# A change to a kernel

A Trainium2 kernel in raw Bass. Each change is traced through the code before it is run; then its result is given, and at the end why.

## The inputs

The reference program's inputs, by name, type and shape:

~~~text
x: float32 [128, 128, 128]
adj: float32 [128, 128]
L0_gnn_edge_bias: float32 [128, 128]
L0_gnn_gate_weight: float32 [128, 1]
L0_gnn_bias_gate: float32 [128, 1]
L0_gnn_out_edge_bias: float32 [128, 128]
L0_gnn_out_gate_weight: float32 [128, 1]
L0_gnn_out_bias_gate: float32 [128, 1]
L0_gnn_loop_gate: float32 [128, 1]
L1_gnn_Wg0: float32 [128, 128]
L1_gnn_bg0: float32 [128]
L1_gnn_Wg1: float32 [128, 128]
L1_gnn_bg1: float32 [128]
L1_gnn_Wih: float32 [4, 512, 128]
L1_gnn_Whh: float32 [4, 512, 128]
L1_gnn_bih: float32 [4, 512]
L1_gnn_bhh: float32 [4, 512]
L2_gnn_W1: float32 [256, 128]
L2_gnn_b1: float32 [256]
L2_gnn_g1: float32 [256]
L2_gnn_be1: float32 [256]
L2_gnn_W2: float32 [128, 256]
L2_gnn_b2: float32 [128]
L2_gnn_g2: float32 [128]
L2_gnn_be2: float32 [128]
L3_gnn_W: float32 [128, 384]
~~~

## The kernel

This version passes the check below. Parts that the changes do not touch are left out, as marked.

~~~python
from contextlib import ExitStack
import concourse.bass as bass
from concourse import mybir
F32 = mybir.dt.float32
ALU = mybir.AluOpType
ACT = mybir.ActivationFunctionType
AX = mybir.AxisListType.X
B, N, D = 128, 128, 128
GB = 4
S = 2
NIT = B // (GB * S)
NG = B // GB
C = GB * N
H1 = 2
NH, HD = 4, 32
EPS = 1e-5
MASKED = -3.0e38
MAXW = 4
GI, GF, GG, GO = range(4)
class Steps:
    def __init__(self, *names):
        self.at = {n: k + 1 for k, n in enumerate(names)}
        self.total = len(names)
    def done(self, it, name):
        return it * self.total + (self.total + self.at[name])
    def done_before(self, it, name):
        return it * self.total + self.at[name]
UNITS = [(1, 0, N, 0, GB // 2), (1, 0, N, GB // 2, GB // 2)]
UNITS += [(p, j, N // p, 0, GB) for p in range(2, MAXW + 1) for j in range(p)]
NU = len(UNITS)
PRE_PE = Steps("gates", "in", "out", "x1t", "xw0", "ax0", "xw1", "ax1")
PRE_DVE = Steps("gates", "in", "acc_in", "out", "acc_out", "y", "stats", "aggr", "x1", "xw0", "xw1")
PRE_ACT = Steps("gates", "loop", "x1t", "h1", "h2")
PRE_POOL = Steps("veps", "rstd")
CELL_PE = Steps(*[f"{u}{x}" for u in range(NU) for x in ("ig", "fo")])
CELL_ACT = Steps(*[f"{u}{x}" for u in range(NU) for x in (("i", "g", "o", "t") if UNITS[u][1] == 0 else ("i", "g", "f", "o", "t"))])
CELL_DVE = Steps(*[f"{u}{x}" for u in range(NU) for x in (("c", "h") if UNITS[u][1] == 0 else ("ig", "fc", "c", "h"))])
POST_PE = Steps("hT", "agg", "w1a", "w1b")
POST_DVE = Steps("y", "stats", "aggr", "x2", "bna", "bnb")
POST_ACT = Steps("agg")
POST_POOL = Steps("veps", "rstd")
KEEP = Steps("keep")
MLP_PE = Steps("w1a", "w1b", "w2")
MLP_ACT = Steps("h0", "h1", "out")
MLP_DVE = Steps("bn")
FILL = {
    0: [("post", 0, "hT"), ("pre", 0, "gates")], 1: [("post", 1, "hT"), ("pre", 1, "gates")],
    2: [("pre", 0, "in"), ("post", 0, "stats")], 3: [("pre", 0, "acc_in"), ("pre", 1, "in"), ("keep", 0, "keep")],
    4: [("pre", 0, "out"), ("pre", 1, "acc_in"), ("keep", 1, "keep")], 5: [("post", 1, "stats"), ("pre", 1, "out")],
    6: [("pre", 0, "y")], 7: [("pre", 1, "y")],
    8: [("pre", 0, "stats"), ("post", 0, "x2")], 9: [("pre", 1, "stats"), ("post", 1, "x2")],
    10: [("pre", 0, "x1"), ("post", 0, "agg")], 11: [("pre", 1, "x1"), ("post", 1, "agg")],
    12: [("pre", 0, "x1t"), ("post", 0, "w1a")], 13: [("pre", 1, "x1t"), ("post", 1, "w1a")],
    14: [("pre", 0, "xw0"), ("post", 0, "w1b")], 15: [("pre", 1, "xw0")], 16: [("pre", 0, "ax0"), ("post", 1, "w1b")],
    17: [("pre", 1, "ax0")], 18: [("pre", 0, "xw1")], 19: [("pre", 1, "xw1")], 20: [("pre", 0, "ax1")],
    21: [("pre", 1, "ax1")],
}
SHIFT = {"pre": 1, "keep": 0, "post": -1}
IN_PE, IN_ACT = Steps("zt"), Steps("z")
IN_DVE, IN_POOL = Steps("y", "stats", "aggr", "x3"), Steps("veps", "rstd")
QKV_PE, QKV_ACT = Steps("x3t", "k", "q", "v"), Steps("x3t", "k", "q", "v")
ATT_PE = Steps("sc0", "sc1", "sc2", "pt0", "sc3", "pt1", "pv0", "pt2", "pv1", "pt3", "pv2", "pv3")
ATT_ACT = Steps("exp0", "exp1", "pt0", "exp2", "pt1", "exp3", "pt2", "pt3")
ATT_DVE = Steps("m0", "max0", "m1", "max1", "m2", "max2", "m3", "max3")
ATT_POOL = Steps("sub0", "sub1", "sub2", "sub3")
SAVE_ACT = Steps("x3k")
OUT_DVE, OUT_POOL, OUT_ACT = Steps("rec", "att", "stats", "aggr"), Steps("y", "veps", "rstd", "mr", "shift"), Steps("out")
def exists(it):
    return not isinstance(it, int) or 0 <= it < NIT
def over(eng, body, ahead=1):
    for it in range(-ahead, 1):
        body(it)
    with eng.Fori(1, NIT - ahead) as it:
        body(it)
    for it in range(NIT - ahead, NIT + 1):
        body(it)
def build(nc, t, out):
    x2_dram = nc.dram_tensor("x2_dram", (N, B, D), F32, kind="Internal").ap()
    with ExitStack() as top:
        def sb(name, shape, ctx=top):
            return ctx.enter_context(nc.sbuf_tensor(name, shape, F32))
        def sem(name, ctx=top):
            return ctx.enter_context(nc.semaphore(name))
        def flat(ap):
            return ap.rearrange("p a b -> p (a b)")
        bank = [top.enter_context(nc.psum_tensor(f"bank{k}", [128, 512], F32)) for k in range(8)]
# ... lines 87 to 90 left out
        w1T = sb("w1T", [128, H1 * 128])
        w2T = sb("w2T", [128, H1, 128])
        w3 = sb("w3", [128, 3 * D])
# ... lines 94 to 96 left out
        bn1_par = sb("bn1_par", [128, 3, H1])
        bn2_par = sb("bn2_par", [128, 3])
        carrier = sem("carrier")
        consts_in = sem("consts_in")
        def settle(eng):
            eng.sem_inc(carrier, 1)
        with ExitStack() as one:
            def sb1(name, shape):
                return sb(name, shape, one)
            adj, adjT = sb1("adj", [128, 128]), sb1("adjT", [128, 128])
            w_inT, w_outT = sb1("w_inT", [128, 128]), sb1("w_outT", [128, 128])
            a_hatT = sb1("a_hatT", [128, 128])
            eb, oeb = sb1("eb", [128, 128]), sb1("oeb", [128, 128])
            gate_w, gate_b = sb1("gate_w", [128, 3]), sb1("gate_b", [128, 3])
            wg0, wg1 = sb1("wg0", [128, 128]), sb1("wg1", [128, 128])
            bg0, bg1 = sb1("bg0", [128, 128]), sb1("bg1", [128, 128])
            wihT, whhT = sb1("wihT", [128, MAXW, 512]), sb1("whhT", [128, MAXW, 512])
            bih, bhh, b_cell = (sb1(n, [128, MAXW * 4]) for n in ("bih", "bhh", "b_cell"))
            deg = sb1("deg", [128, 8])
            x_t = [sb1(f"x_t{s}", [128, GB, D]) for s in range(S)]
            x_f = [sb1(f"x_f{s}", [128, GB, N]) for s in range(S)]
            gz, sg = ([sb1(f"{n}{s}", [128, GB, 3]) for s in range(S)] for n in ("gz", "sg"))
            y1 = [sb1(f"y1_{s}", [128, GB, D]) for s in range(S)]
            x1 = [sb1(f"x1_{s}", [128, GB, D]) for s in range(S)]
            x1k = [sb1(f"x1k{s}", [128, GB, D]) for s in range(S)]
            x1T, xw, h1T, u_in, u_out = ([sb1(f"{n}{s}", [128, GB, D]) for s in range(S)] for n in ("x1T", "xw", "h1T", "u_in", "u_out"))
            hT = [sb1(f"hT{s}", [128, GB, N]) for s in range(S)]
            seq = [sb1(f"seq{s}", [128, GB, N]) for s in range(S)]
            hid = [sb1(f"hid{s}", [128, 256]) for s in range(S)]
# ... lines 126 to 136 left out
            with ExitStack() as zero:
                pool_set, dve_set, dve_link, pe_set = (sem(n, zero) for n in ("pool_set", "dve_set", "dve_link", "pe_set"))
                tmp, tmp2, origin, an = (sb(n, [128, 128], zero) for n in ("tmp", "tmp2", "origin", "an"))
                with nc.Block() as block:
                    loads = [(adj, t["adj"]), (adjT, t["adjT"]), (eb, t["eb"]), (oeb, t["oeb"]), (gate_w, t["gate_w"]),
                             (wg0, t["wg0"]), (wg1, t["wg1"]), (bg0, t["bg0"].partition_broadcast(128)),
                             (bg1, t["bg1"].partition_broadcast(128)), (wihT, t["wihT"]), (whhT, t["whhT"]),
                             (bih, t["bih"]), (bhh, t["bhh"]), (w1T, t["w1T"]), (w2T, t["w2T"]), (w3, t["w3"]),
                             (bn1_par, t["bn1"]), (bn2_par, t["bn2"])]
                    @block.sync
                    def _(sp):
                        for dst, src in loads:
                            sp.dma_start(dst[:], src).then_inc(consts_in, 16)
                        sp.dma_start(gate_b[:, 0:2], t["gate_b"]).then_inc(consts_in, 16)
                        sp.wait_ge(consts_in, 16 * (len(loads) + 1))
                    @block.gpsimd
                    def _(pool):
                        pool.memset(ident[:], 0.0).then_inc(pool_set, 1)
                        pool.memset(minus_half[:], -0.5).then_inc(pool_set, 1)
                        pool.wait_ge(pool_set, 2)
                        pool.affine_select(out=ident[:], in_=ident[:], compare_op=ALU.not_equal, fill=1.0, base=0,
                                           pattern=[[-1, 128]], channel_multiplier=1).then_inc(pool_set, 1)
                        pool.memset(gate_b[:, 2:3], 0.0).then_inc(pool_set, 1)
                        pool.wait_ge(dve_set, 11)
                        pool.tensor_tensor(deg[:, 4:5], deg[:, 3:4], minus_half[:, 0:1], ALU.pow).then_inc(pool_set, 1)
                    @block.vector
                    def _(dve):
                        done = [0]
                        def step(ins):
                            done[0] += 1
                            ins.then_inc(dve_set, 1)
                            dve.wait_ge(dve_set, done[0])
                        dve.wait_ge(consts_in, 16 * (len(loads) + 1))
                        dve.wait_ge(pool_set, 3)
                        step(nc.vector.tensor_scalar(tmp[:], adjT[:], 0.0, None, ALU.is_gt))
                        step(nc.vector.scalar_tensor_tensor(tmp2[:], adjT[:], 0.0, tmp[:], ALU.min, ALU.add))
# ... lines 173 to 180 left out
                        nc.vector.reduce_sum(deg[:, 1:2], tmp[:], AX)
                        nc.vector.reduce_sum(deg[:, 2:3], tmp2[:], AX).then_inc(dve_link, 1)
                        dve.wait_ge(dve_link, 1)
                        nc.vector.tensor_tensor(deg[:, 5:6], deg[:, 1:2], deg[:, 2:3], ALU.subtract).then_inc(dve_link, 1)
                        dve.wait_ge(dve_link, 2)
                        step(nc.vector.tensor_tensor(deg[:, 3:4], deg[:, 0:1], deg[:, 5:6], ALU.add))
                        step(nc.vector.tensor_scalar(mask[:], adj[:], 0.0, MASKED, ALU.is_equal, ALU.mult))
                        step(nc.vector.tensor_tensor(b_cell[:], bih[:], bhh[:], ALU.add))
                        dve.wait_ge(pool_set, 5)
                        step(nc.vector.tensor_scalar(tmp[:], ident[:], deg[:, 4:5], None, ALU.mult))
                        dve.wait_ge(pe_set, 1)
                        step(nc.vector.tensor_scalar(a_hatT[:], bank[0][:, 0:128], deg[:, 4:5], None, ALU.mult))
                    @block.tensor
                    def _(pe):
                        pe.wait_ge(dve_set, 14)
                        pe.matmul(bank[0][:, 0:128], an[:], tmp[:], start=True, stop=True).then_inc(pe_set, 1)
            x_in = [sem(f"x_in{s}", one) for s in range(S)]
            x2_out = [sem(f"x2_out{s}", one) for s in range(S)]
            agg_out = [sem(f"agg_out{s}", one) for s in range(S)]
            pre_pe, pre_act, pre_dve, pre_pool, keep_pool, cell_pe, cell_act, cell_dve, post_pe, post_act, post_dve, post_pool = (
# ... lines 201 to 203 left out
            PB = [bank[0], bank[1]]
            QB = [bank[2], bank[3]]
            PT, QT = [tile[0], tile[1]], [tile[2], tile[3]]
            GATE = [[bank[4], bank[5]], [bank[6], bank[7]]]
            def group(it, s):
                return bass.ds(it * (S * GB) + s * GB, GB)
            def body_of(unit, piece):
                def body(it):
                    def fill(k):
                        for stage, s, name in FILL[k]:
                            if exists(it + SHIFT[stage]):
                                piece(stage, it + SHIFT[stage], s, name)
                    for u in range(NU):
                        for s in range(S):
                            k = S * u + s
                            if exists(it):
                                unit(it, s, u, lambda k=k: fill(k))
                            else:
                                fill(k)
                return body
            with nc.Block() as block:
                @block.sync
                def _(sp):
                    for s in range(S):
                        sp.sem_inc(x2_out[s], 16)
                        sp.sem_inc(agg_out[s], 16)
                    def body(it):
                        if exists(it - 1):
                            for s in range(S):
                                sp.wait_ge(post_dve[s], POST_DVE.done(it - 1, "x2"))
                                settle(sp)
                                sp.dma_start(x2_dram[:, group(it - 1, s), :], x2[s][:]).then_inc(x2_out[s], 16)
                                sp.wait_ge(post_act[s], POST_ACT.done(it - 1, "agg"))
                                settle(sp)
                                sp.dma_start(agg_all[:, group(it - 1, s), :], agg[s][:]).then_inc(agg_out[s], 16)
                        if exists(it + 2):
                            for s in range(S):
                                sp.wait_ge(pre_dve[s], PRE_DVE.done_before(it + 2, "y"))
                                settle(sp)
                                sp.wait_ge(pre_pe[s], PRE_PE.done_before(it + 2, "gates"))
                                settle(sp)
                                sp.dma_start(x_t[s][:], t["x_t"][:, group(it + 2, s), :]).then_inc(x_in[s], 16)
                                sp.dma_start(x_f[s][:], t["x_f"][:, group(it + 2, s), :]).then_inc(x_in[s], 16)
                    for it in (-2, -1, 0):
                        body(it)
                    with sp.Fori(1, NIT - 2) as it:
                        body(it)
                    for it in (NIT - 2, NIT - 1, NIT):
                        body(it)
                    for s in range(S):
                        sp.wait_ge(agg_out[s], 16 * NIT + 16)
                        sp.wait_ge(x2_out[s], 16 * NIT + 16)
                @block.tensor
                def _(pe):
                    for s in range(S):
                        pe.sem_inc(pre_pe[s], PRE_PE.total)
                        pe.sem_inc(cell_pe[s], CELL_PE.total)
                        pe.sem_inc(post_pe[s], POST_PE.total)
                    def per_graph(dst, stationary, moving, transpose=False):
                        for b in range(GB):
                            if transpose:
                                last = pe.transpose(dst[:, b, :], stationary[:, b, :], ident[:])
                            else:
                                last = pe.matmul(dst[:, b, :], stationary[:, b, :], moving, start=True, stop=True)
                        return last
                    def pre(it, s, name):
                        if name == "gates":
                            pe.wait_ge(pre_act[s], PRE_ACT.done_before(it, "h2"))
                            pe.wait_ge(x_in[s], it * 32 + 32)
                            for b in range(GB):
                                last = pe.matmul(PB[s][:, 3 * b:3 * b + 3], x_f[s][:, b, :], gate_w[:], start=True, stop=True)
                            last.then_inc(pre_pe[s], 1)
                        elif name == "in":
                            pe.wait_ge(pre_dve[s], PRE_DVE.done(it, "gates"))
                            pe.matmul(PB[s][:], w_inT[:], flat(x_t[s][:]), start=True, stop=True).then_inc(pre_pe[s], 1)
                        elif name == "out":
                            pe.wait_ge(pre_dve[s], PRE_DVE.done(it, "in"))
                            pe.matmul(PB[s][:], w_outT[:], flat(x_t[s][:]), start=True, stop=True).then_inc(pre_pe[s], 1)
                        elif name == "x1t":
                            pe.wait_ge(pre_dve[s], PRE_DVE.done(it, "x1"))
                            per_graph(PT[s], x1[s], None, True).then_inc(pre_pe[s], 1)
                        elif name == "xw0":
                            pe.wait_ge(pre_act[s], PRE_ACT.done(it, "x1t"))
                            per_graph(PT[s], x1T[s], wg0[:]).then_inc(pre_pe[s], 1)
                        elif name == "ax0":
                            pe.wait_ge(pre_dve[s], PRE_DVE.done(it, "xw0"))
                            per_graph(PT[s], xw[s], adjT[:]).then_inc(pre_pe[s], 1)
                        elif name == "xw1":
                            pe.wait_ge(pre_act[s], PRE_ACT.done(it, "h1"))
                            per_graph(PT[s], h1T[s], wg1[:]).then_inc(pre_pe[s], 1)
                        elif name == "ax1":
                            pe.wait_ge(pre_dve[s], PRE_DVE.done(it, "xw1"))
                            per_graph(PT[s], xw[s], adjT[:]).then_inc(pre_pe[s], 1)
                    def cell(it, s, u, inside):
                        p, j, nw, b0, nb = UNITS[u]
                        n = nw * nb
# ... lines 300 to 332 left out
                    def post(it, s, name):
# ... lines 334 to 340 left out
                        elif name == "w1a":
                            pe.wait_ge(post_act[s], POST_ACT.done(it, "agg"))
                            pe.matmul(QB[s][:], w1T[:, 0:128], flat(agg[s][:]), start=True, stop=True).then_inc(post_pe[s], 1)
                        elif name == "w1b":
                            pe.wait_ge(post_dve[s], POST_DVE.done(it, "bna"))
                            pe.matmul(QB[s][:], w1T[:, 128:256], flat(agg[s][:]), start=True, stop=True).then_inc(post_pe[s], 1)
                    def piece(stage, it, s, name):
                        if stage != "keep":
                            (pre if stage == "pre" else post)(it, s, name)
                    over(pe, body_of(cell, piece))
                @block.scalar
                def _(act):
                    for s in range(S):
                        act.sem_inc(pre_act[s], PRE_ACT.total)
                        act.sem_inc(cell_act[s], CELL_ACT.total)
                        act.sem_inc(post_act[s], POST_ACT.total)
                    def piece(stage, it, s, name):
                        if name == "gates":
                            act.wait_ge(pre_dve[s], PRE_DVE.done(it, "gates"))
                            act.activation(sg[s][:], gz[s][:], ACT.Sigmoid).then_inc(pre_act[s], 1)
                        elif name == "in":
                            act.wait_ge(pre_act[s], PRE_ACT.done(it, "gates"))
                            for b in range(GB):
                                last = act.activation(y1[s][:, b, :], x_t[s][:, b, :], ACT.Copy, scale=sg[s][:, b, 2:3])
                            last.then_inc(pre_act[s], 1)
                        elif name == "x1t":
                            act.wait_ge(pre_pe[s], PRE_PE.done(it, "x1t"))
                            act.activation(x1T[s][:], PT[s], ACT.Copy).then_inc(pre_act[s], 1)
                        elif name == "ax0":
                            act.wait_ge(pre_pe[s], PRE_PE.done(it, "ax0"))
                            act.activation(h1T[s][:], PT[s], ACT.Relu).then_inc(pre_act[s], 1)
                        elif name == "ax1":
                            act.wait_ge(pre_pe[s], PRE_PE.done(it, "ax1"))
                            act.activation(hT[s][:], PT[s], ACT.Relu).then_inc(pre_act[s], 1)
                        elif name == "agg":
                            act.wait_ge(agg_out[s], it * 16 + 16)
                            act.wait_ge(post_pe[s], POST_PE.done(it, "agg"))
                            act.activation(agg[s][:], QT[s], ACT.Copy).then_inc(post_act[s], 1)
                    def cell(it, s, u, inside):
                        p, j, nw, b0, nb = UNITS[u]
                        n = nw * nb
# ... lines 382 to 402 left out
                def _(dve):
# ... lines 404 to 407 left out
                    def pre(it, s, name):
                        def own(step):
                            dve.wait_ge(pre_dve[s], PRE_DVE.done(it, step))
                        def wide(m):
                            return m[:].unsqueeze(1).broadcast_to([128, GB, m.shape[-1]])
                        if name == "gates":
                            dve.wait_ge(pre_pe[s], PRE_PE.done(it, "gates"))
                            dve.tensor_tensor(gz[s][:], PB[s][:, 0:3 * GB].rearrange("p (b g) -> p b g", g=3), wide(gate_b),
                                              ALU.add).then_inc(pre_dve[s], 1)
                        elif name == "in":
                            dve.wait_ge(pre_pe[s], PRE_PE.done(it, "in"))
                            dve.tensor_tensor(u_in[s][:], PT[s], wide(eb), ALU.add).then_inc(pre_dve[s], 1)
                        elif name == "out":
                            dve.wait_ge(pre_pe[s], PRE_PE.done(it, "out"))
                            dve.tensor_tensor(u_out[s][:], PT[s], wide(oeb), ALU.add).then_inc(pre_dve[s], 1)
                        elif name == "acc_in":
                            own("in")
                            dve.wait_ge(pre_act[s], PRE_ACT.done(it, "loop"))
                            for b in range(GB):
                                last = dve.scalar_tensor_tensor(y1[s][:, b, :], u_in[s][:, b, :], sg[s][:, b, 0:1],
                                                                y1[s][:, b, :], ALU.mult, ALU.add)
                            last.then_inc(pre_dve[s], 1)
                        elif name == "y":
                            own("out")
                            for b in range(GB):
                                last = dve.scalar_tensor_tensor(y1[s][:, b, :], u_out[s][:, b, :], sg[s][:, b, 1:2],
                                                                y1[s][:, b, :], ALU.mult, ALU.add)
                            last.then_inc(pre_dve[s], 1)
                            own("acc_out")
                            dve.scalar_tensor_tensor(y1[s][:], y1[s][:], 0.0, x_t[s][:], ALU.max, ALU.add).then_inc(pre_dve[s], 1)
                        elif name == "stats":
                            own("y")
# ... lines 440 to 448 left out
                        elif name == "x1":
                            dve.wait_ge(keep_pool[s], KEEP.done_before(it, "keep"))
                            dve.wait_ge(pre_pool[s], PRE_POOL.done(it, "rstd"))
                            settle(dve)
                            for b in range(GB):
                                last = dve.tensor_scalar(x1[s][:, b, :], y1[s][:, b, :], ln_mv[s][:, b, 0:1],
                                                         ln_r[s][:, b:b + 1], ALU.subtract, ALU.mult)
                            last.then_inc(pre_dve[s], 1)
                        elif name in ("xw0", "xw1"):
                            dve.wait_ge(pre_pe[s], PRE_PE.done(it, name))
                            dve.tensor_tensor(xw[s][:], PT[s], wide(bg0 if name == "xw0" else bg1), ALU.add).then_inc(pre_dve[s], 1)
                    def cell(it, s, u, inside):
                        p, j, nw, b0, nb = UNITS[u]
                        n = nw * nb
                        a, b, c, d = (x[s][:, 0:n] for x in (gi, gg, cc, ig))
                        dve.wait_ge(cell_act[s], CELL_ACT.done(it, f"{u}g"))
                        dve.tensor_tensor(c if j == 0 else d, a, b, ALU.mult).then_inc(cell_dve[s], 1)
                        if j:
                            dve.wait_ge(cell_act[s], CELL_ACT.done(it, f"{u}f"))
# ... lines 468 to 481 left out
                        def own(step):
                            dve.wait_ge(post_dve[s], POST_DVE.done(it, step))
                            settle(dve)
# ... lines 485 to 510 left out
                    def piece(stage, it, s, name):
                        if stage != "keep":
                            (pre if stage == "pre" else post)(it, s, name)
                    over(dve, body_of(cell, piece))
                @block.gpsimd
                def _(pool):
                    for s in range(S):
                        pool.sem_inc(pre_pool[s], PRE_POOL.total)
                        pool.sem_inc(keep_pool[s], KEEP.total)
                        pool.sem_inc(post_pool[s], POST_POOL.total)
                    def rstd(r, mv, done, steps, it):
                        settle(pool)
                        pool.tensor_scalar(r[:], mv[:, :, 1], EPS, None, ALU.add).then_inc(done, 1)
                        pool.wait_ge(done, steps.done(it, "veps"))
                        pool.tensor_tensor(r[:], r[:], minus_half[:], ALU.pow).then_inc(done, 1)
                    def piece(stage, it, s, name):
                        if stage == "pre" and name == "stats":
                            pool.wait_ge(pre_dve[s], PRE_DVE.done(it, "aggr"))
                            rstd(ln_r[s], ln_mv[s], pre_pool[s], PRE_POOL, it)
                        elif name == "stats":
                            pool.wait_ge(post_dve[s], POST_DVE.done(it, "aggr"))
                            rstd(post_r[s], post_mv[s], post_pool[s], POST_POOL, it)
                        elif name == "keep":
                            pool.wait_ge(post_dve[s], POST_DVE.done_before(it, "y"))
                            settle(pool)
                            pool.wait_ge(pre_dve[s], PRE_DVE.done(it, "x1"))
                            settle(pool)
                            pool.tensor_copy(x1k[s][:], x1[s][:]).then_inc(keep_pool[s], 1)
                    over(pool, body_of(lambda it, s, u, inside: inside(), piece))
# ... lines 540 to 546 left out
            def step(ins):
                ins.then_inc(s_dve, 1)
                count[0] += 1
                dve.wait_ge(s_dve, count[0])
# ... lines 551 to 560 left out
        def bn_mean(mv, n):
            return bn1_mv[:, :, 0] if n == H1 else bn2_mv[:, 0:1]
# ... lines 563 to 578 left out
                def _(pool):
                    bn_pool(pool, bn1_dve, bn1_pool, H1, bn1_mv[:, :, 1], bn1_scale[:])
                @block.tensor
                def _(pe):
                    for s in range(S):
                        pe.sem_inc(mlp_pe[s], MLP_PE.total)
                    with pe.Fori(0, NIT) as it:
                        for s in range(S):
                            for h in range(H1):
                                pe.wait_ge(mlp_act[s], MLP_ACT.done_before(it, f"h{h}"))
                                settle(pe)
                                pe.matmul(W1B[s][h][:], w1T[:, h * 128:(h + 1) * 128], cols(it, s), start=True,
                                          stop=True).then_inc(mlp_pe[s], 1)
                        for s in range(S):
                            pe.wait_ge(mlp_act[s], MLP_ACT.done_before(it, "out"))
                            pe.wait_ge(mlp_dve[s], MLP_DVE.done_before(it, "bn"))
                            for h in range(H1):
                                pe.wait_ge(mlp_act[s], MLP_ACT.done(it, f"h{h}"))
                                last = pe.matmul(W2B[s][:], w2T[:, h, :], hid1[s][:, h, :], start=(h == 0),
                                                 stop=(h == H1 - 1))
                            last.then_inc(mlp_pe[s], 1)
                @block.scalar
                def _(act):
                    for s in range(S):
                        act.sem_inc(mlp_act[s], MLP_ACT.total)
                    act.wait_ge(bn1_dve, BN1_DONE)
                    with act.Fori(0, NIT) as it:
                        for s in range(S):
                            for h, name in enumerate(("w1a", "w1b")):
                                act.wait_ge(mlp_pe[s], MLP_PE.done(it, name))
                                act.activation(hid1[s][:, h, :], W1B[s][h][:], ACT.Relu, bias=bn1_shift[:, h:h + 1],
                                               scale=bn1_scale[:, h:h + 1]).then_inc(mlp_act[s], 1)
                        for s in range(S):
                            act.wait_ge(mlp_dve[s], MLP_DVE.done(it, "bn"))
                            settle(act)
                            act.activation(cols(it, s), W2B[s][:].rearrange("p (b n) -> p b n", b=GB),
                                           ACT.Copy).then_inc(mlp_act[s], 1)
                @block.vector
                def _(dve):
                    for s in range(S):
                        dve.sem_inc(mlp_dve[s], MLP_DVE.total)
                    n = bn_dve(dve, bn1_dve, bn1_pool, H1, [bn1_stats[:, h, :, :].rearrange("p a b -> p (a b)") for h in range(H1)],
                               [bn1_mv[:, h, :] for h in range(H1)], bn1_par[:, 0, :], bn1_par[:, 1, :], bn1_par[:, 2, :],
                               bn1_scale[:], bn1_shift[:])
                    assert n == BN1_DONE
                    with dve.Fori(0, NIT) as it:
                        for s in range(S):
                            dve.wait_ge(mlp_pe[s], MLP_PE.done(it, "w2"))
                            settle(dve)
                            dve.bn_stats(bn2_stats[:, bass.ds(it * S + s, 1), :].rearrange("p a b -> p (a b)"),
                                         W2B[s][:]).then_inc(mlp_dve[s], 1)
        with ExitStack() as three:
            def sb3(name, shape):
                return sb(name, shape, three)
# ... lines 633 to 652 left out
            PTB = [tile[0], tile[1]]
            OB = [bank[6 + k][:, 0:2 * NH * (HD + 1)].rearrange("p (b h e) -> p b h e", b=2, h=NH) for k in range(2)]
            SB, ST = bank[2:6], tile[2:6]
            X3T_T, K_B, Q_B, V_B, Z_T = 3, 0, 1, 1, 2
            BN2_DONE = 1 + 5
            SCALE = float(1.0 / HD ** 0.5)
            def group3(it, s):
                return bass.ds(it * (S * GB) + s * GB, GB)
# ... lines 661 to 663 left out
                def body(it):
                    for s in range(S):
                        for b in range(GB):
                            slot(it, s, b)
# ... lines 668 to 677 left out
                def _(sp):
                    for s in range(S):
                        sp.sem_inc(out_done[s], 16)
                    def load(it, s):
                        sp.wait_ge(in_dve[s], IN_DVE.done_before(it, "y"))
                        settle(sp)
                        sp.dma_start(x2b[s][:], x2_dram[:, group3(it, s), :]).then_inc(x2_in[s], 16)
                    def store(it, s):
                        sp.wait_ge(out_act[s], OUT_ACT.done(it, "out"))
                        settle(sp)
                        sp.dma_start(out[:, group3(it, s), :], fin[s][:]).then_inc(out_done[s], 16)
                    def body(it):
                        for s in range(S):
                            each(it, s, 4, load)
                            each(it, s, -2, store)
                    over(sp, body, 2)
                    for s in range(S):
                        sp.wait_ge(out_done[s], 16 * NIT + 16)
# ... lines 696 to 942 left out
def kernel(**inputs):
# ... lines 944 to 947 left out
    l0, l1, l2 = "L0_gnn_", "L1_gnn_", "L2_gnn_"
    def gates_last(b):
        return b.reshape(MAXW, 4, 128).transpose(2, 0, 1).reshape(128, MAXW * 4)
    lay = {
        "x_t": a["x"].transpose(1, 0, 2), "x_f": a["x"].transpose(2, 0, 1),
        "adj": a["adj"], "adjT": a["adj"].T,
        "eb": a[l0 + "edge_bias"], "oeb": a[l0 + "out_edge_bias"],
        "gate_w": np.concatenate([a[l0 + "gate_weight"], a[l0 + "out_gate_weight"], a[l0 + "loop_gate"]], 1),
        "gate_b": np.concatenate([a[l0 + "bias_gate"], a[l0 + "out_bias_gate"]], 1),
        "wg0": a[l1 + "Wg0"], "wg1": a[l1 + "Wg1"], "bg0": a[l1 + "bg0"], "bg1": a[l1 + "bg1"],
        "wihT": a[l1 + "Wih"].transpose(2, 0, 1), "whhT": a[l1 + "Whh"].transpose(2, 0, 1),
# ... lines 959 to 966 left out
    t = {k: nc.dram_tensor(f"in_{k}", arrays[f"in_{k}"].shape, F32, kind="ExternalInput").ap() for k in lay}
    out = nc.dram_tensor("out_dram", (N, B, D), F32, kind="ExternalOutput").ap()
# ... lines 969 to 972 left out
~~~

## The check

Each version is built for the chip and then run in the instruction-level simulator with its race detector on. The run must end, and the outputs must be finite and agree with the reference within bounds. A version can fail by a data race, a semaphore race, a deadlock, NaN or inf, wrong values, a read of memory that it has not written, or a refusal by the build. The simulator fills memory that was never written with NaN and refuses most reads of bytes that still belong to an earlier tile.

## Change 1, to the kernel above

~~~diff
--- before.py
+++ after.py
@@ -28,10 +28,10 @@
 UNITS = [(1, 0, N, 0, GB // 2), (1, 0, N, GB // 2, GB // 2)]
 UNITS += [(p, j, N // p, 0, GB) for p in range(2, MAXW + 1) for j in range(p)]
 NU = len(UNITS)
-PRE_PE = Steps("gates", "in", "out", "x1t", "xw0", "ax0", "xw1", "ax1")
-PRE_DVE = Steps("gates", "in", "acc_in", "out", "acc_out", "y", "stats", "aggr", "x1", "xw0", "xw1")
-PRE_ACT = Steps("gates", "loop", "x1t", "h1", "h2")
-PRE_POOL = Steps("veps", "rstd")
+PRE_PE = Steps("in", "out", "ax0", "xw0", "xw1", "ax1")
+PRE_DVE = Steps("in", "sum", "gates", "out", "acc_in", "acc_out", "y", "stats", "aggr", "x1", "xw0", "xw1")
+PRE_ACT = Steps("gates", "loop", "ax0", "h1", "h2")
+PRE_POOL = Steps("dot", "veps", "rstd")
 CELL_PE = Steps(*[f"{u}{x}" for u in range(NU) for x in ("ig", "fo")])
 CELL_ACT = Steps(*[f"{u}{x}" for u in range(NU) for x in (("i", "g", "o", "t") if UNITS[u][1] == 0 else ("i", "g", "f", "o", "t"))])
 CELL_DVE = Steps(*[f"{u}{x}" for u in range(NU) for x in (("c", "h") if UNITS[u][1] == 0 else ("ig", "fc", "c", "h"))])
@@ -44,16 +44,16 @@
 MLP_ACT = Steps("h0", "h1", "out")
 MLP_DVE = Steps("bn")
 FILL = {
-    0: [("post", 0, "hT"), ("pre", 0, "gates")], 1: [("post", 1, "hT"), ("pre", 1, "gates")],
-    2: [("pre", 0, "in"), ("post", 0, "stats")], 3: [("pre", 0, "acc_in"), ("pre", 1, "in"), ("keep", 0, "keep")],
-    4: [("pre", 0, "out"), ("pre", 1, "acc_in"), ("keep", 1, "keep")], 5: [("post", 1, "stats"), ("pre", 1, "out")],
-    6: [("pre", 0, "y")], 7: [("pre", 1, "y")],
-    8: [("pre", 0, "stats"), ("post", 0, "x2")], 9: [("pre", 1, "stats"), ("post", 1, "x2")],
-    10: [("pre", 0, "x1"), ("post", 0, "agg")], 11: [("pre", 1, "x1"), ("post", 1, "agg")],
-    12: [("pre", 0, "x1t"), ("post", 0, "w1a")], 13: [("pre", 1, "x1t"), ("post", 1, "w1a")],
-    14: [("pre", 0, "xw0"), ("post", 0, "w1b")], 15: [("pre", 1, "xw0")], 16: [("pre", 0, "ax0"), ("post", 1, "w1b")],
-    17: [("pre", 1, "ax0")], 18: [("pre", 0, "xw1")], 19: [("pre", 1, "xw1")], 20: [("pre", 0, "ax1")],
-    21: [("pre", 1, "ax1")],
+    0: [("post", 0, "hT"), ("pre", 0, "dot")], 1: [("post", 1, "hT"), ("pre", 1, "dot")],
+    2: [("post", 0, "stats"), ("pre", 0, "in")], 3: [("pre", 0, "gates"), ("pre", 1, "in")],
+    4: [("pre", 0, "loop"), ("pre", 0, "out"), ("pre", 1, "gates"), ("keep", 0, "keep")],
+    5: [("pre", 0, "acc_in"), ("pre", 1, "loop"), ("pre", 1, "out"), ("keep", 1, "keep")],
+    6: [("post", 1, "stats"), ("pre", 1, "acc_in")], 7: [("pre", 0, "y")], 8: [("pre", 1, "y")],
+    9: [("pre", 0, "stats")], 10: [("pre", 1, "stats"), ("post", 0, "x2")], 11: [("pre", 0, "x1"), ("post", 1, "x2")],
+    12: [("pre", 1, "x1"), ("post", 0, "agg")], 13: [("pre", 0, "ax0"), ("post", 1, "agg")],
+    14: [("pre", 1, "ax0"), ("post", 0, "w1a")], 15: [("pre", 0, "xw0"), ("post", 1, "w1a")],
+    16: [("pre", 1, "xw0"), ("post", 0, "w1b")], 17: [("pre", 0, "h1"), ("post", 1, "w1b")],
+    18: [("pre", 1, "h1"), ("pre", 0, "xw1")], 19: [("pre", 1, "xw1")], 20: [("pre", 0, "ax1")], 21: [("pre", 1, "ax1")],
 }
 SHIFT = {"pre": 1, "keep": 0, "post": -1}
 IN_PE, IN_ACT = Steps("zt"), Steps("z")
@@ -67,8 +67,8 @@
 OUT_DVE, OUT_POOL, OUT_ACT = Steps("rec", "att", "stats", "aggr"), Steps("y", "veps", "rstd", "mr", "shift"), Steps("out")
 def exists(it):
     return not isinstance(it, int) or 0 <= it < NIT
-def over(eng, body, ahead=1):
-    for it in range(-ahead, 1):
+def over(eng, body, ahead=1, first=None):
+    for it in range(-ahead if first is None else first, 1):
         body(it)
     with eng.Fori(1, NIT - ahead) as it:
         body(it)
@@ -97,7 +97,7 @@
         bn1_par = sb("bn1_par", [128, 3, H1])
         bn2_par = sb("bn2_par", [128, 3])
         carrier = sem("carrier")
-        consts_in = sem("consts_in")
+        adj_in, consts_in, weights_in = sem("adj_in"), sem("consts_in"), sem("weights_in")
         def settle(eng):
             eng.sem_inc(carrier, 1)
         with ExitStack() as one:
@@ -107,19 +107,20 @@
             w_inT, w_outT = sb1("w_inT", [128, 128]), sb1("w_outT", [128, 128])
             a_hatT = sb1("a_hatT", [128, 128])
             eb, oeb = sb1("eb", [128, 128]), sb1("oeb", [128, 128])
-            gate_w, gate_b = sb1("gate_w", [128, 3]), sb1("gate_b", [128, 3])
+            gate_w, gate_b = sb1("gate_w", [128, 3, 128]), sb1("gate_b", [128, 3])
             wg0, wg1 = sb1("wg0", [128, 128]), sb1("wg1", [128, 128])
             bg0, bg1 = sb1("bg0", [128, 128]), sb1("bg1", [128, 128])
+            a_bg0 = sb1("a_bg0", [128, 128])
             wihT, whhT = sb1("wihT", [128, MAXW, 512]), sb1("whhT", [128, MAXW, 512])
             bih, bhh, b_cell = (sb1(n, [128, MAXW * 4]) for n in ("bih", "bhh", "b_cell"))
             deg = sb1("deg", [128, 8])
             x_t = [sb1(f"x_t{s}", [128, GB, D]) for s in range(S)]
-            x_f = [sb1(f"x_f{s}", [128, GB, N]) for s in range(S)]
-            gz, sg = ([sb1(f"{n}{s}", [128, GB, 3]) for s in range(S)] for n in ("gz", "sg"))
+            dot = [sb1(f"dot{s}", [128, 3, GB, D]) for s in range(S)]
+            gz, sg = ([sb1(f"{n}{s}", [128, 3, GB]) for s in range(S)] for n in ("gz", "sg"))
             y1 = [sb1(f"y1_{s}", [128, GB, D]) for s in range(S)]
             x1 = [sb1(f"x1_{s}", [128, GB, D]) for s in range(S)]
             x1k = [sb1(f"x1k{s}", [128, GB, D]) for s in range(S)]
-            x1T, xw, h1T, u_in, u_out = ([sb1(f"{n}{s}", [128, GB, D]) for s in range(S)] for n in ("x1T", "xw", "h1T", "u_in", "u_out"))
+            axT, xw, h1T, u_in, u_out = ([sb1(f"{n}{s}", [128, GB, D]) for s in range(S)] for n in ("axT", "xw", "h1T", "u_in", "u_out"))
             hT = [sb1(f"hT{s}", [128, GB, N]) for s in range(S)]
             seq = [sb1(f"seq{s}", [128, GB, N]) for s in range(S)]
             hid = [sb1(f"hid{s}", [128, 256]) for s in range(S)]
@@ -138,17 +139,19 @@
                 pool_set, dve_set, dve_link, pe_set = (sem(n, zero) for n in ("pool_set", "dve_set", "dve_link", "pe_set"))
                 tmp, tmp2, origin, an = (sb(n, [128, 128], zero) for n in ("tmp", "tmp2", "origin", "an"))
                 with nc.Block() as block:
-                    loads = [(adj, t["adj"]), (adjT, t["adjT"]), (eb, t["eb"]), (oeb, t["oeb"]), (gate_w, t["gate_w"]),
-                             (wg0, t["wg0"]), (wg1, t["wg1"]), (bg0, t["bg0"].partition_broadcast(128)),
-                             (bg1, t["bg1"].partition_broadcast(128)), (wihT, t["wihT"]), (whhT, t["whhT"]),
-                             (bih, t["bih"]), (bhh, t["bhh"]), (w1T, t["w1T"]), (w2T, t["w2T"]), (w3, t["w3"]),
-                             (bn1_par, t["bn1"]), (bn2_par, t["bn2"])]
+                    adj_loads = [(adj, t["adj"]), (adjT, t["adjT"])]
+                    loads = [(bih, t["bih"]), (bhh, t["bhh"]), (bg0, t["bg0"].partition_broadcast(128)),
+                             (gate_w, t["gate_w"].partition_broadcast(128)), (eb, t["eb"]), (oeb, t["oeb"]), (wg0, t["wg0"]),
+                             (wg1, t["wg1"]), (bg1, t["bg1"].partition_broadcast(128)), (bn1_par, t["bn1"]),
+                             (bn2_par, t["bn2"])]
+                    CONSTS = 16 * (len(loads) + 1)
                     @block.sync
                     def _(sp):
+                        for dst, src in adj_loads:
+                            sp.dma_start(dst[:], src).then_inc(adj_in, 16)
                         for dst, src in loads:
                             sp.dma_start(dst[:], src).then_inc(consts_in, 16)
                         sp.dma_start(gate_b[:, 0:2], t["gate_b"]).then_inc(consts_in, 16)
-                        sp.wait_ge(consts_in, 16 * (len(loads) + 1))
                     @block.gpsimd
                     def _(pool):
                         pool.memset(ident[:], 0.0).then_inc(pool_set, 1)
@@ -166,7 +169,7 @@
                             done[0] += 1
                             ins.then_inc(dve_set, 1)
                             dve.wait_ge(dve_set, done[0])
-                        dve.wait_ge(consts_in, 16 * (len(loads) + 1))
+                        dve.wait_ge(adj_in, 16 * len(adj_loads))
                         dve.wait_ge(pool_set, 3)
                         step(nc.vector.tensor_scalar(tmp[:], adjT[:], 0.0, None, ALU.is_gt))
                         step(nc.vector.scalar_tensor_tensor(tmp2[:], adjT[:], 0.0, tmp[:], ALU.min, ALU.add))
@@ -185,15 +188,20 @@
                         dve.wait_ge(dve_link, 2)
                         step(nc.vector.tensor_tensor(deg[:, 3:4], deg[:, 0:1], deg[:, 5:6], ALU.add))
                         step(nc.vector.tensor_scalar(mask[:], adj[:], 0.0, MASKED, ALU.is_equal, ALU.mult))
+                        dve.wait_ge(consts_in, CONSTS)
                         step(nc.vector.tensor_tensor(b_cell[:], bih[:], bhh[:], ALU.add))
                         dve.wait_ge(pool_set, 5)
                         step(nc.vector.tensor_scalar(tmp[:], ident[:], deg[:, 4:5], None, ALU.mult))
                         dve.wait_ge(pe_set, 1)
                         step(nc.vector.tensor_scalar(a_hatT[:], bank[0][:, 0:128], deg[:, 4:5], None, ALU.mult))
+                        dve.wait_ge(pe_set, 2)
+                        step(nc.vector.tensor_copy(a_bg0[:], bank[1][:, 0:128]))
                     @block.tensor
                     def _(pe):
                         pe.wait_ge(dve_set, 14)
                         pe.matmul(bank[0][:, 0:128], an[:], tmp[:], start=True, stop=True).then_inc(pe_set, 1)
+                        pe.wait_ge(consts_in, CONSTS)
+                        pe.matmul(bank[1][:, 0:128], bg0[:], adjT[:], start=True, stop=True).then_inc(pe_set, 1)
             x_in = [sem(f"x_in{s}", one) for s in range(S)]
             x2_out = [sem(f"x2_out{s}", one) for s in range(S)]
             agg_out = [sem(f"agg_out{s}", one) for s in range(S)]
@@ -205,6 +213,7 @@
             QB = [bank[2], bank[3]]
             PT, QT = [tile[0], tile[1]], [tile[2], tile[3]]
             GATE = [[bank[4], bank[5]], [bank[6], bank[7]]]
+            weight_loads = [(wihT, t["wihT"]), (whhT, t["whhT"]), (w1T, t["w1T"]), (w2T, t["w2T"]), (w3, t["w3"])]
             def group(it, s):
                 return bass.ds(it * (S * GB) + s * GB, GB)
             def body_of(unit, piece):
@@ -240,11 +249,11 @@
                             for s in range(S):
                                 sp.wait_ge(pre_dve[s], PRE_DVE.done_before(it + 2, "y"))
                                 settle(sp)
-                                sp.wait_ge(pre_pe[s], PRE_PE.done_before(it + 2, "gates"))
-                                settle(sp)
                                 sp.dma_start(x_t[s][:], t["x_t"][:, group(it + 2, s), :]).then_inc(x_in[s], 16)
-                                sp.dma_start(x_f[s][:], t["x_f"][:, group(it + 2, s), :]).then_inc(x_in[s], 16)
-                    for it in (-2, -1, 0):
+                    body(-2)
+                    for dst, src in weight_loads:
+                        sp.dma_start(dst[:], src).then_inc(weights_in, 16)
+                    for it in (-1, 0):
                         body(it)
                     with sp.Fori(1, NIT - 2) as it:
                         body(it)
@@ -267,27 +276,19 @@
                                 last = pe.matmul(dst[:, b, :], stationary[:, b, :], moving, start=True, stop=True)
                         return last
                     def pre(it, s, name):
-                        if name == "gates":
+                        if name == "in":
                             pe.wait_ge(pre_act[s], PRE_ACT.done_before(it, "h2"))
-                            pe.wait_ge(x_in[s], it * 32 + 32)
-                            for b in range(GB):
-                                last = pe.matmul(PB[s][:, 3 * b:3 * b + 3], x_f[s][:, b, :], gate_w[:], start=True, stop=True)
-                            last.then_inc(pre_pe[s], 1)
-                        elif name == "in":
-                            pe.wait_ge(pre_dve[s], PRE_DVE.done(it, "gates"))
+                            pe.wait_ge(x_in[s], it * 16 + 16)
                             pe.matmul(PB[s][:], w_inT[:], flat(x_t[s][:]), start=True, stop=True).then_inc(pre_pe[s], 1)
                         elif name == "out":
                             pe.wait_ge(pre_dve[s], PRE_DVE.done(it, "in"))
                             pe.matmul(PB[s][:], w_outT[:], flat(x_t[s][:]), start=True, stop=True).then_inc(pre_pe[s], 1)
-                        elif name == "x1t":
+                        elif name == "ax0":
                             pe.wait_ge(pre_dve[s], PRE_DVE.done(it, "x1"))
-                            per_graph(PT[s], x1[s], None, True).then_inc(pre_pe[s], 1)
+                            per_graph(PT[s], x1[s], adjT[:]).then_inc(pre_pe[s], 1)
                         elif name == "xw0":
-                            pe.wait_ge(pre_act[s], PRE_ACT.done(it, "x1t"))
-                            per_graph(PT[s], x1T[s], wg0[:]).then_inc(pre_pe[s], 1)
-                        elif name == "ax0":
-                            pe.wait_ge(pre_dve[s], PRE_DVE.done(it, "xw0"))
-                            per_graph(PT[s], xw[s], adjT[:]).then_inc(pre_pe[s], 1)
+                            pe.wait_ge(pre_act[s], PRE_ACT.done(it, "ax0"))
+                            pe.matmul(PB[s][:], wg0[:], flat(axT[s][:]), start=True, stop=True).then_inc(pre_pe[s], 1)
                         elif name == "xw1":
                             pe.wait_ge(pre_act[s], PRE_ACT.done(it, "h1"))
                             per_graph(PT[s], h1T[s], wg1[:]).then_inc(pre_pe[s], 1)
@@ -347,7 +348,10 @@
                     def piece(stage, it, s, name):
                         if stage != "keep":
                             (pre if stage == "pre" else post)(it, s, name)
-                    over(pe, body_of(cell, piece))
+                    body = body_of(cell, piece)
+                    body(-1)
+                    pe.wait_ge(weights_in, 16 * len(weight_loads))
+                    over(pe, body, first=0)
                 @block.scalar
                 def _(act):
                     for s in range(S):
@@ -355,20 +359,19 @@
                         act.sem_inc(cell_act[s], CELL_ACT.total)
                         act.sem_inc(post_act[s], POST_ACT.total)
                     def piece(stage, it, s, name):
-                        if name == "gates":
+                        if name == "loop":
                             act.wait_ge(pre_dve[s], PRE_DVE.done(it, "gates"))
                             act.activation(sg[s][:], gz[s][:], ACT.Sigmoid).then_inc(pre_act[s], 1)
-                        elif name == "in":
                             act.wait_ge(pre_act[s], PRE_ACT.done(it, "gates"))
                             for b in range(GB):
-                                last = act.activation(y1[s][:, b, :], x_t[s][:, b, :], ACT.Copy, scale=sg[s][:, b, 2:3])
+                                last = act.activation(y1[s][:, b, :], x_t[s][:, b, :], ACT.Copy, scale=sg[s][:, 2, b:b + 1])
                             last.then_inc(pre_act[s], 1)
-                        elif name == "x1t":
-                            act.wait_ge(pre_pe[s], PRE_PE.done(it, "x1t"))
-                            act.activation(x1T[s][:], PT[s], ACT.Copy).then_inc(pre_act[s], 1)
                         elif name == "ax0":
                             act.wait_ge(pre_pe[s], PRE_PE.done(it, "ax0"))
-                            act.activation(h1T[s][:], PT[s], ACT.Relu).then_inc(pre_act[s], 1)
+                            act.activation(axT[s][:], PT[s], ACT.Copy).then_inc(pre_act[s], 1)
+                        elif name == "h1":
+                            act.wait_ge(pre_dve[s], PRE_DVE.done(it, "xw0"))
+                            act.activation(h1T[s][:], xw[s][:], ACT.Relu).then_inc(pre_act[s], 1)
                         elif name == "ax1":
                             act.wait_ge(pre_pe[s], PRE_PE.done(it, "ax1"))
                             act.activation(hT[s][:], PT[s], ACT.Relu).then_inc(pre_act[s], 1)
@@ -411,8 +414,10 @@
                         def wide(m):
                             return m[:].unsqueeze(1).broadcast_to([128, GB, m.shape[-1]])
                         if name == "gates":
-                            dve.wait_ge(pre_pe[s], PRE_PE.done(it, "gates"))
-                            dve.tensor_tensor(gz[s][:], PB[s][:, 0:3 * GB].rearrange("p (b g) -> p b g", g=3), wide(gate_b),
+                            dve.wait_ge(pre_pool[s], PRE_POOL.done(it, "dot"))
+                            dve.reduce_sum(gz[s][:], dot[s][:], AX).then_inc(pre_dve[s], 1)
+                            own("sum")
+                            dve.tensor_tensor(gz[s][:], gz[s][:], gate_b[:].unsqueeze(2).broadcast_to([128, 3, GB]),
                                               ALU.add).then_inc(pre_dve[s], 1)
                         elif name == "in":
                             dve.wait_ge(pre_pe[s], PRE_PE.done(it, "in"))
@@ -424,13 +429,13 @@
                             own("in")
                             dve.wait_ge(pre_act[s], PRE_ACT.done(it, "loop"))
                             for b in range(GB):
-                                last = dve.scalar_tensor_tensor(y1[s][:, b, :], u_in[s][:, b, :], sg[s][:, b, 0:1],
+                                last = dve.scalar_tensor_tensor(y1[s][:, b, :], u_in[s][:, b, :], sg[s][:, 0, b:b + 1],
                                                                 y1[s][:, b, :], ALU.mult, ALU.add)
                             last.then_inc(pre_dve[s], 1)
                         elif name == "y":
                             own("out")
                             for b in range(GB):
-                                last = dve.scalar_tensor_tensor(y1[s][:, b, :], u_out[s][:, b, :], sg[s][:, b, 1:2],
+                                last = dve.scalar_tensor_tensor(y1[s][:, b, :], u_out[s][:, b, :], sg[s][:, 1, b:b + 1],
                                                                 y1[s][:, b, :], ALU.mult, ALU.add)
                             last.then_inc(pre_dve[s], 1)
                             own("acc_out")
@@ -456,7 +461,7 @@
                             last.then_inc(pre_dve[s], 1)
                         elif name in ("xw0", "xw1"):
                             dve.wait_ge(pre_pe[s], PRE_PE.done(it, name))
-                            dve.tensor_tensor(xw[s][:], PT[s], wide(bg0 if name == "xw0" else bg1), ALU.add).then_inc(pre_dve[s], 1)
+                            dve.tensor_tensor(xw[s][:], PT[s], wide(a_bg0 if name == "xw0" else bg1), ALU.add).then_inc(pre_dve[s], 1)
                     def cell(it, s, u, inside):
                         p, j, nw, b0, nb = UNITS[u]
                         n = nw * nb
@@ -524,7 +529,14 @@
                         pool.wait_ge(done, steps.done(it, "veps"))
                         pool.tensor_tensor(r[:], r[:], minus_half[:], ALU.pow).then_inc(done, 1)
                     def piece(stage, it, s, name):
-                        if stage == "pre" and name == "stats":
+                        if name == "dot":
+                            pool.wait_ge(pre_dve[s], PRE_DVE.done_before(it, "sum"))
+                            pool.wait_ge(x_in[s], it * 16 + 16)
+                            for g in range(3):
+                                last = pool.tensor_tensor(dot[s][:, g], x_t[s][:], gate_w[:, g:g + 1, :].broadcast_to([128, GB, D]),
+                                                          ALU.mult)
+                            last.then_inc(pre_pool[s], 1)
+                        elif stage == "pre" and name == "stats":
                             pool.wait_ge(pre_dve[s], PRE_DVE.done(it, "aggr"))
                             rstd(ln_r[s], ln_mv[s], pre_pool[s], PRE_POOL, it)
                         elif name == "stats":
@@ -949,10 +961,10 @@
     def gates_last(b):
         return b.reshape(MAXW, 4, 128).transpose(2, 0, 1).reshape(128, MAXW * 4)
     lay = {
-        "x_t": a["x"].transpose(1, 0, 2), "x_f": a["x"].transpose(2, 0, 1),
+        "x_t": a["x"].transpose(1, 0, 2),
         "adj": a["adj"], "adjT": a["adj"].T,
         "eb": a[l0 + "edge_bias"], "oeb": a[l0 + "out_edge_bias"],
-        "gate_w": np.concatenate([a[l0 + "gate_weight"], a[l0 + "out_gate_weight"], a[l0 + "loop_gate"]], 1),
+        "gate_w": np.concatenate([a[l0 + "gate_weight"], a[l0 + "out_gate_weight"], a[l0 + "loop_gate"]], 1).T,
         "gate_b": np.concatenate([a[l0 + "bias_gate"], a[l0 + "out_bias_gate"]], 1),
         "wg0": a[l1 + "Wg0"], "wg1": a[l1 + "Wg1"], "bg0": a[l1 + "bg0"], "bg1": a[l1 + "bg1"],
         "wihT": a[l1 + "Wih"].transpose(2, 0, 1), "whhT": a[l1 + "Whh"].transpose(2, 0, 1),
~~~

### Trace

1. The hunks in order.
 - `Steps`: PRE_PE is reordered to in, out, ax0, xw0, xw1, ax1. PRE_DVE becomes in 1, sum 2, gates 3, out 4, acc_in 5, acc_out 6, y 7 up to xw1 12. PRE_ACT renames x1t to ax0. PRE_POOL gains `dot`.
 - `FILL` is rescheduled, and `over` gains `first`.
 - Semaphores `adj_in` and `weights_in` are added.
 - `gate_w` becomes [128,3,128]. `a_bg0`, `dot` and `axT` are new, `x_f` goes, and `gz`/`sg` become [128,3,GB].
 - Setup loads are split. A matmul into bank[1] and a copy to `a_bg0` are added.
 - SP: one x DMA per group, and weights loaded after `body(-2)`.
 - PE: the gate matmul and transpose go, and ax0/xw0 swap. The weights wait follows `body(-1)`.
 - ACT: `loop`, `ax0` and `h1` pieces.
 - DVE: gates from `dot`, transposed `sg` indices, bias `a_bg0`.
 - Pool: the `dot` piece.
 - Layouts: `x_f` is dropped and `gate_w` transposed.

2. Do the increments follow the step order? For s=0, DVE fills run 2 in, 3 sum and gates, 4 out, 5 acc_in, 7 acc_out and y, 9 stats and aggr, 11 x1, 15 xw0, 18 xw1. For s=1 they run 3, 4, 5, 6, 8, 10, 12, 16, 19. PE s=0 runs 2, 4, 13, 15, 18, 20. ACT s=0 runs loop 4 (two increments), ax0 13, h1 17, h2 20. Pool runs dot 0, then veps and rstd at 9. Each agrees with its `Steps`.

3. Is the new algebra right? Old: x1·Wg0, plus bg0, then multiplied by adjT over nodes. New: ax0 gives [d,m] = sum over n of x1[n,d]·adjT[n,m]. xw0 gives [e,m] = sum over d of wg0[d,e]·axT[d,m]. The bias becomes bg0ᵀ·adjT, [e,m], which is the bank[1] matmul. `flat(axT)` is 512 fp32 columns, one bank. Values agree.

4. Are the gate operands legal? `gate_w` arrives as (3,128) broadcast to 128 partitions. Pool multiplies [128,4,128] slices, all in SBUF, so the GpSimd ban on PSUM is respected. `reduce_sum` turns [128,3,4,128] into [128,3,4], matching `gz`. `sg[s][:, 2, b:b + 1]` is [P,1]. `gate_b` broadcasts over GB. These are consistent.

5. Who writes the setup data before it is read? adj and adjT: DVE waits `adj_in` at 32, both full loads. bih, bhh and the rest: DVE waits CONSTS = 16·12 = 192, and PE waits it before reading bg0. PE reads adjT after dve_set 14, which follows the adj wait. `a_bg0` is copied after pe_set 2. The five weights are awaited by PE at 80 before its first cell, since `body(-1)` runs no cell. The lines that make w_inT are left out.

6. Can x_t be overwritten under Pool, PE or ACT? SP waits only on `done_before(it + 2, "y")`, which for it=-1 is 12+7=19, that is y of iteration 0. DVE y follows acc_out after PE out (via DVE out), after ACT loop (acc_in waits it), and after Pool dot (gates waits it). That wait covers every reader. x_in rises by 16 per trip, and waits of 16, 32 and so on match; a later DMA starts only after y, so increments do not mix.

7. Reuse of the other buffers. dot: Pool waits `done_before(it, "sum")`, so the previous reduce has finished. xw: DVE xw1 waits PE xw1, which waits ACT h1, the reader of the xw0 result. PB[s]: xw0 waits ACT ax0, xw1 waits h1 (itself after DVE xw0 read PB), and ax1 waits DVE xw1. All closed.

8. Does every same-engine dependence in DVE `pre` still have its wait? sum to gates: `own("sum")` stands between. in to acc_in: `own("in")`. In `y`, the first loop reads `u_out[s]` and `y1[s][:, b, :]`, after `own("out")`. y1 was last written by acc_in on the same engine. Before the change acc_in was 3 and out was 4, so waiting for out also waited for acc_in. Now out is 4 and acc_in 5. For iteration 0, `own("out")` waits for 12+4=16, while acc_in raises the semaphore to 17. The wait is met before acc_in completes.

9. Does some other wait close that gap? Run the first body, it=-1, where no cell, post or keep exists. The DVE stream from fill 5 is:
 - acc_in(0), four instructions, last one bringing pre_dve[0] to 17;
 - out(1), which waits pre_pe[1] out;
 - fill 6: acc_in(1), after `own("in")` on s=1 and pre_act[1] loop;
 - fill 7: `own("out")` on s=0, value 16, then acc_out(0) reading and rewriting y1[0].

 PE out(1) depends on DVE in(1), issued at fill 3. ACT loop(1) depends on DVE gates(1), issued at fill 4. Both precede acc_in(0), so neither says acc_in(0) completed. No wait on DVE between acc_in(0) and acc_out(0) names 17 or anything derived from it.

10. Does queue order suffice? The Trainium skill's VectorE page says the DRAIN between ops is no data-visibility fence and that a same-engine read-after-write is not made safe by it; it also records that one intervening DVE op removed the stale read in its measurement. Five such instructions intervene here, so values may well be right on silicon. The ordering is still carried by no semaphore, and the check runs a race detector. The kernel elsewhere places an explicit wait on such pairs, such as `own("acc_out")` before the next read of y1.

11. Is s=1 exposed in that pass? Between acc_in(1) and acc_out(1), y(0) executes `own("acc_out")` on s=0, a wait on a DVE instruction issued later than acc_in(1). As the kernel's `last.then_inc` idiom relies on, that covers the earlier one. From it=0 on, cell waits lie between fills 5 and 7 and may close s=0 through ACT; parts of `cell` are left out. The certain exposure is s=0 in the first pass.

12. Deadlock? In the first pass, Pool dot needs only x_in and the initial counts. DVE in needs PE in. DVE gates needs dot, ACT loop needs gates, acc_in needs loop, y needs out. There is no cycle in the printed part. SBUF grows about 10 KiB per partition (dot 12288, gate_w about 1.5 KiB, a_bg0 512, less x_f 4096); the total cannot be formed.

13. Weighing: algebra, step counts, DMA guards and new buffers hold. The wait `own("out")` lost its cover of acc_in when the steps were reordered, leaving acc_out(0) of iteration 0 unordered against acc_in(0) on y1[0]. This needs no particular timing to be unordered. The forecast is a data race on y1, with residual doubt over whether the detector accepts same-queue distance.

Verdict before the run: it fails with a data race (chance of passing: 14 in 100).

### Result

The version failed with a data race.

~~~text
RaceCondition: Single-core race (core 0)
READ(y1_0) without proper synchronization with prior op WRITE(y1_0) which is DVE instruction #27, but this READ is only synchronized with DVE instructions through #26.
Prior Instruction I-1829 : DVE TensorScalarPtr wait:S[pre_act0]>=7 out=[dt.float32@y1_0_set:[[512, 128], [1, 128]]] in=[dt.float32@u_in0_set:[[512, 128], [1, 128]], dt.float32@sg0_set:[[12, 128], [1, 1]], dt.float32@y1_0_set:[[512, 128], [1, 128]]] op0=AluOpType.mult reverse0=False op1=AluOpType.add reverse1=False apply_transpose=False is_tensor_scalar_addr=False is_scalar_tensor_tensor=True is_tensor_tensor_scan=False negate_second_output=False 
Current Instruction I-1842 : DVE TensorScalarPtr wait:S[pre_dve0]>=16 out=[dt.float32@y1_0_set:[[512, 128], [1, 128]]] in=[dt.float32@u_out0_set:[[512, 128], [1, 128]], dt.float32@sg0_set+4:[[12, 128], [1, 1]], dt.float32@y1_0_set:[[512, 128], [1, 128]]] op0=AluOpType.mult reverse0=False op1=AluOpType.add reverse1=False apply_transpose=False is_tensor_scalar_addr=False is_scalar_tensor_tensor=True is_tensor_tensor_scan=False negate_second_output=False 
~~~

## Trying a fix

Step 9 found it: DVE #27 is the last acc_in write of y1_0, raising pre_dve0 to 17, while acc_out waits only for 16 and so knows #26. The wait in `y` must name acc_in; its 17 includes out's 16 and orders both inputs.

~~~diff
--- before.py
+++ after.py
@@ -434,5 +434,5 @@
                             last.then_inc(pre_dve[s], 1)
                         elif name == "y":
-                            own("out")
+                            own("acc_in")
                             for b in range(GB):
                                 last = dve.scalar_tensor_tensor(y1[s][:, b, :], u_out[s][:, b, :], sg[s][:, 1, b:b + 1],
~~~

For iteration 0 the wait becomes 12+5=17, reached only when out and acc_in have both completed, so y1 and u_out are ordered in either slot and in every iteration. acc_in is issued earlier on DVE in fills 5 and 6, so no deadlock or count change follows. Other printed own-step waits still name the last writer. The remaining risk is a fault hidden behind this one, in left-out lines or in the new space total. Chance of passing: 85 in 100.

The patched version passed the check.

The run confirms that waiting for `acc_in` closes the race; the patched version was not run on a chip. The patch cures the fault and gives up no part of the change. Two phrases of the try are wrong. In "#27 is the last acc_in write", the printed write has no offset, so it is slice b=0, the first of four, and only the fourth raises pre_dve0 to 17. "and so knows #26" does not follow from the 16, which covers DVE only through `out` of s=0. The two operations of s=1's `gates` come after that and just before `acc_in` of s=0. They are covered because `acc_in` of s=1 waits for ACT `loop` of s=1, which waited for them.

## Why change 1 failed

A later read on the same engine needs a wait that covers the write, or an explicit drain between the two. The rule comes from the message, and the Trainium skill's VectorE page agrees that the DRAIN is no visibility fence. Before the change `acc_in` was step 3 and `out` step 4, so `own("out")` covered both.

On a chip, that page measured that one intervening DVE op removes the stale read. Eight lie between the two accesses to each slice: three of the loops, `out` of s=1 and four of `acc_in`. Harm is therefore unlikely, though this pair on a chip is not run.

The trace in hindsight. The forecast before the first run was right. Steps 8 and 9 decided it, and both hold.

The result settles the doubt of step 13: the detector does not accept distance on one queue. The space total that step 12 could not form is settled by the patched version, which passes and adds no buffer. Steps 5 and 11 leaned on left-out lines: the code that makes w_inT, and `cell` for later trips.

To carry over. When steps counted on one semaphore are reordered, recheck each wait that named the later of two steps to cover both. List every buffer its consumer reads or writes, and confirm that this wait, or another one that orders the consumer, covers each earlier write to it and, where the consumer writes it, each earlier read of it.
